# Whole-row Wq loading and splitting in the prologue, and a redistribution of the last pair's softmax scaling, probability transposes and oT low parts between GpSimd and the Vector engine

A Trainium2 kernel in raw Bass, reviewed for correctness before it was run.

## The reference

~~~python
import numpy as np
import jax
import jax.numpy as jnp
def _softmax(x, axis=-1):
    return jax.nn.softmax(x, axis=axis)
def _gelu(x):
    return jax.nn.gelu(x, approximate=True)
def _silu(x):
    return jax.nn.silu(x)
def _sigmoid(x):
    return jax.nn.sigmoid(x)
def _layernorm(x, axis=-1, eps=1e-05):
    m = jnp.mean(x, axis=axis, keepdims=True)
    v = jnp.var(x, axis=axis, keepdims=True)
    return (x - m) / jnp.sqrt(v + eps)
def _scatter_add(tgt, idx, src, axis=0):
    return tgt.at[idx].add(src)
def _segment_sum(src, seg, n):
    return jax.ops.segment_sum(src, seg, n)
kernel_name = 'mk_adj_resnorm_d1_adj_r2_b193d0'
def setup_inputs(seed: int=0):
    np.random.seed(seed)
    _w = jnp.asarray
    def _rec_inputs():
        import jax
        import jax.numpy as jnp
        _gk = jax.random.key(seed)
        x = 7.22e-05 + 1 * jax.random.normal(jax.random.fold_in(_gk, 1), (128, 64, 512), jnp.float32)
        _w = (1.0 + jnp.arange(64, dtype=jnp.float32)) ** (-0.5)
        _w = _w / _w.mean()
        _pij = jnp.clip(0.125 * _w[:, None] * _w[None, :], 0.0, 1.0)
        _a = jax.random.uniform(jax.random.fold_in(_gk, 2), (128, 64, 64)) < _pij
        _a = jnp.logical_or(_a, jnp.eye(64, dtype=bool))
        adj = _a.astype(jnp.int32)
        return (x, adj)
    x, adj = _rec_inputs()
    def _L0_gnn_setup():
        import jax, jax.numpy as jnp
        import numpy as np
        import math
        D_MODEL = 512
        N_HEADS = 16
        D_HEAD = D_MODEL // N_HEADS
        B, S = (4, 1024)
        key = jax.random.key(seed)
        ks = jax.random.split(key, 10)
        x = jax.random.normal(ks[0], (B, S, D_MODEL), dtype=jnp.float32)
        mask = jax.random.randint(ks[1], (B, S, S), 0, 2, dtype=jnp.int32)
        eye = jnp.eye(S, dtype=jnp.int32)[None]
        mask = jnp.maximum(mask, eye)
        std = 1.0 / math.sqrt(D_MODEL)
        Wq = jax.random.normal(ks[2], (D_MODEL, D_MODEL), dtype=jnp.float32) * std
        Wk = jax.random.normal(ks[3], (D_MODEL, D_MODEL), dtype=jnp.float32) * std
        Wv = jax.random.normal(ks[4], (D_MODEL, D_MODEL), dtype=jnp.float32) * std
        Wo = jax.random.normal(ks[5], (D_MODEL, D_MODEL), dtype=jnp.float32) * std
        bq = jnp.zeros((D_MODEL,), dtype=jnp.float32)
        bk = jnp.zeros((D_MODEL,), dtype=jnp.float32)
        bv = jnp.zeros((D_MODEL,), dtype=jnp.float32)
        bo = jnp.zeros((D_MODEL,), dtype=jnp.float32)
        return {'x': x, 'mask': mask, 'Wq': Wq, 'bq': bq, 'Wk': Wk, 'bk': bk, 'Wv': Wv, 'bv': bv, 'Wo': Wo, 'bo': bo}
    _L0_gnn_all = _L0_gnn_setup()
    _L0_gnn_in = {k: v for k, v in _L0_gnn_all.items() if k in ('Wq', 'bq', 'Wk', 'bk', 'Wv', 'bv', 'Wo', 'bo')}
    del _L0_gnn_all
    return {'x': x, 'adj': adj, 'L0_gnn_Wq': _L0_gnn_in['Wq'], 'L0_gnn_bq': _L0_gnn_in['bq'], 'L0_gnn_Wk': _L0_gnn_in['Wk'], 'L0_gnn_bk': _L0_gnn_in['bk'], 'L0_gnn_Wv': _L0_gnn_in['Wv'], 'L0_gnn_bv': _L0_gnn_in['bv'], 'L0_gnn_Wo': _L0_gnn_in['Wo'], 'L0_gnn_bo': _L0_gnn_in['bo']}
def reference(x, adj, L0_gnn_Wq, L0_gnn_bq, L0_gnn_Wk, L0_gnn_bk, L0_gnn_Wv, L0_gnn_bv, L0_gnn_Wo, L0_gnn_bo):
    import jax
    import jax.numpy as jnp
    def _L0_gnn_ref(x, mask, Wq, bq, Wk, bk, Wv, bv, Wo, bo):
        import jax, jax.numpy as jnp
        import numpy as np
        import math
        D_MODEL = 512
        N_HEADS = 16
        D_HEAD = D_MODEL // N_HEADS
        B, S = (4, 1024)
        b, s, _ = x.shape
        scale = 1.0 / math.sqrt(D_HEAD)
        def heads(t):
            return t.reshape(b, s, N_HEADS, D_HEAD).transpose(0, 2, 1, 3)
        q = heads(x @ Wq + bq)
        k = heads(x @ Wk + bk)
        v = heads(x @ Wv + bv)
        scores = jnp.einsum('bhqd,bhkd->bhqk', q, k) * scale
        scores = jnp.where(mask[:, None] == 0, -jnp.inf, scores)
        attn = jax.nn.softmax(scores, axis=-1)
        out = jnp.einsum('bhqk,bhkd->bhqd', attn, v)
        out = out.transpose(0, 2, 1, 3).reshape(b, s, D_MODEL)
        return out @ Wo + bo
    x = _layernorm(x + _L0_gnn_ref(x, adj, L0_gnn_Wq, L0_gnn_bq, L0_gnn_Wk, L0_gnn_bk, L0_gnn_Wv, L0_gnn_bv, L0_gnn_Wo, L0_gnn_bo), axis=-1)
    return x
_drawn_inputs = setup_inputs
def setup_inputs(seed=0):
    import zlib
    import numpy as np
    out = dict(_drawn_inputs(seed))
    spreads = {'L0_gnn_bq': (0.0, 0.1),
     'L0_gnn_bk': (0.0, 0.1),
     'L0_gnn_bv': (0.0, 0.1),
     'L0_gnn_bo': (0.0, 0.1)}
    factors = {}
    for name, (base, spread) in spreads.items():
        noise = np.random.default_rng([zlib.crc32(name.encode()), seed]).standard_normal(out[name].shape)
        drawn = base * np.exp(spread * noise) if base else spread * noise
        out[name] = jnp.asarray(drawn.astype(out[name].dtype))
    for name, factor in factors.items():
        out[name] = (out[name] * factor).astype(out[name].dtype)
    return out
~~~

## The kernel before

This version passed the check below.

~~~python
import concourse.bass as bass
from concourse import mybir
from contextlib import ExitStack
def graph_attention_layernorm(nc, xT, adjP, bias_cols, identity_in, x, Wq, Wk, Wv, Wo, bo, out):
    F32 = mybir.dt.float32
    F32R = mybir.dt.float32r
    I32 = mybir.dt.int32
    ALU = mybir.AluOpType
    ACT = mybir.ActivationFunctionType
    AX = mybir.AxisListType
    BATCHES, NODES, D = x.shape
    HEADS = 16
    DH = D // HEADS
    P = 128
    CH = D // P
    HC = P // DH
    PAIRS = BATCHES // 2
    GP = 4
    GN = GP * P
    SCALE = float(DH) ** -0.5
    NEG = -1.0e30
    EPS = 1e-5
    V_LAG, S_LAG, T_LAG = 3, 4, 5
    O_LAG, N_LAG = 6, 7
    AHEAD = 4
    STEPS = PAIRS + N_LAG
    LAST_TWO = PAIRS + O_LAG - 2
    RB = 4
    VB = 4
    TURN = 8
    LOOP_END = PAIRS - TURN
    HALVES = ((0, CH // 2), (CH // 2, CH))
    x_v = x.rearrange("b n d -> (b n) d")
    out_v = out.rearrange("b n d -> (b n) d")
    ctx = ExitStack()
    with ctx:
        def sb(name, shape, dt=F32):
            return ctx.enter_context(nc.sbuf_tensor(name, shape, dt))
        def pb(name, shape):
            return ctx.enter_context(nc.psum_tensor(name, shape, F32))
        def sem(name):
            return ctx.enter_context(nc.semaphore(name))
        w_hi = {n: sb(f"w{n}_hi", [P, CH, D], F32R) for n in "qkvo"}
        w_lo = {n: sb(f"w{n}_lo", [P, CH, D], F32R) for n in "qkvo"}
        w_stage = sb("w_stage", [P, 2, CH, D])
        x_raw = sb("x_raw", [P, 2, CH, P])
        x_hi = sb("x_hi", [P, 2, CH, GN], F32R)
        x_lo = sb("x_lo", [P, 2, CH, GN], F32R)
        qT = sb("qT", [P, 2, CH, GN])
        kT = sb("kT", [P, 2, CH, GN])
        v_sb = sb("v_sb", [P, VB, D])
        k_diag = sb("k_diag", [P, 2, CH, 2, HC, NODES])
        scores = sb("scores", [P, 2, HEADS, NODES])
        probsT = sb("probsT", [P, HEADS, 2, NODES])
        oT = sb("oT", [P, CH, 2, NODES])
        oT_hi = sb("oT_hi", [P, CH, P], F32R)
        oT_lo = sb("oT_lo", [P, CH, P], F32R)
        resid = sb("resid", [P, RB, D])
        bo_rows = sb("bo_rows", [P, D])
        biases = sb("biases", [P, 3, CH])
        bq_col, bk_col, bv_col = (biases[:, i, :] for i in range(3))
        adj_sb = sb("adj_sb", [P, GP, NODES], I32)
        no_edge = sb("no_edge", [P, GP, NODES])
        row_max = sb("row_max", [P, 2, HEADS])
        row_sum = sb("row_sum", [P, 2, HEADS])
        row_inv = sb("row_inv", [P, 2, HEADS])
        stats = sb("stats", [P, nc.vector.BN_STATS_DIM])
        mean_var = sb("mean_var", [P, 2, 2])
        var_eps = sb("var_eps", [P, 1])
        rstd = sb("rstd", [P, 2])
        minus_half = sb("minus_half", [P, 1])
        identity = sb("identity", [P, P])
        ps_v = pb("ps_v", [P, D])
        ps_qk = [pb(f"ps_qk{i}", [P, GN]) for i in range(2)]
        ps_out = [pb(f"ps_out{i}", [P, D]) for i in range(2)]
        ps_scores = pb("ps_scores", [P, HEADS, NODES])
        ps_oT = pb("ps_oT", [P, CH, 2, NODES])
        x_first_in = [sem(f"x_first_in{c}") for c in range(CH)]
        wq_first_in = [sem(f"wq_first_in{c}") for c in range(CH)]
        wq_rest_in = sem("wq_rest_in")
        weights_in = {n: sem(f"weights_in_{n}") for n in "kvo"}
        biases_in = sem("biases_in")
        identity_loaded = sem("identity_loaded")
        bo_in = sem("bo_in")
        x_raw_in = [sem(f"x_raw_in{i}") for i in range(2)]
        adj_in = sem("adj_in")
        resid_in = [sem(f"resid_in{i}") for i in range(RB)]
        stored = [sem(f"stored{i}") for i in range(RB)]
        half_ready = sem("half_ready")
        k_diag_zero = sem("k_diag_zero")
        probsT_zero = sem("probsT_zero")
        w_hi_ready = sem("w_hi_ready")
        w_vo_hi_ready = sem("w_vo_hi_ready")
        w_lo_ready = sem("w_lo_ready")
        x_hi_ready = sem("x_hi_ready")
        x_lo_ready = sem("x_lo_ready")
        v_done = sem("v_done")
        v_ready = sem("v_ready")
        qk_done = [sem(f"qk{i}_done") for i in range(2)]
        qk_out = [sem(f"qk{i}_out") for i in range(2)]
        k_diag_ready = sem("k_diag_ready")
        scores_done = sem("scores_done")
        no_edge_ready = sem("no_edge_ready")
        scores_masked = sem("scores_masked")
        max_ready = sem("max_ready")
        shifted = sem("shifted")
        exp_ready = sem("exp_ready")
        sum_ready = sem("sum_ready")
        inv_ready = sem("inv_ready")
        probs_ready = sem("probs_ready")
        probsT_ready = sem("probsT_ready")
        attended = sem("attended")
        oT_ready = sem("oT_ready")
        oT_hi_ready = sem("oT_hi_ready")
        oT_lo_ready = sem("oT_lo_ready")
        oT_part_ready = sem("oT_part_ready")
        oT_hi_part_ready = sem("oT_hi_part_ready")
        oT_lo_part_ready = sem("oT_lo_part_ready")
        oT_lo_last_ready = sem("oT_lo_last_ready")
        projected = sem("projected")
        resid_biased = sem("resid_biased")
        y_ready = sem("y_ready")
        stats_ready = sem("stats_ready")
        mean_var_ready = sem("mean_var_ready")
        var_eps_ready = sem("var_eps_ready")
        rstd_ready = sem("rstd_ready")
        normed = sem("normed")
        waits_passed = {e: sem(f"waits_passed{i}") for i, e in enumerate((nc.gpsimd, nc.vector))}
        block = ctx.enter_context(nc.Block())
        def steps(engine, step):
            for s in range(TURN):
                step(s, s)
            with engine.Fori(1, LOOP_END // TURN) as turn:
                for j in range(TURN):
                    step(turn * TURN + j, TURN + j)
            for s in range(LOOP_END, STEPS):
                step(s, s)
        def has_pair(r, lag):
            return 0 <= r - lag < PAIRS
        def wait(engine, semaphore, value):
            if not isinstance(value, int) or value > 0:
                engine.wait_ge(semaphore, value)
        def wait_apart(engine, semaphore, value):
            wait(engine, semaphore, value)
            if not isinstance(value, int):
                engine.sem_inc(waits_passed[engine], 1)
        def qk_chunk(r, i):
            u = 2 * (r % GP) + i
            return "qk"[u // CH], u % CH
        x_first = scores[:].rearrange("p a h k -> p (a h k)").rearrange("p (c n) -> p c n", n=GN)
        WQ_PARTS = slice(0, 2 * P), slice(2 * P, D)
        staged = {"q": qT[:, 1], "k": kT[:, 1], "v": w_stage[:, 0], "o": w_stage[:, 1]}
        @block.sync
        def _(sp):
            def load_x(s, r):
                sp.dma_start(x_raw[:, r % 2], xT[:, bass.ds(s, 1)].rearrange("p t c n -> p (t c) n")
                             ).then_inc(x_raw_in[r % 2], 16)
            for c in range(CH):
                sp.dma_start(x_first[:, c, :].rearrange("p (t n) -> p t n", n=P), xT[:, 0:GP, c, :]).then_inc(x_first_in[c], 16)
                sp.dma_start(staged["q"][:, c, WQ_PARTS[0]],
                             Wq[c * P:(c + 1) * P, WQ_PARTS[0]]).then_inc(wq_first_in[c], 16)
            sp.dma_start(staged["q"][:, :, WQ_PARTS[1]],
                         Wq.rearrange("(c p) n -> p c n", p=P)[:, :, WQ_PARTS[1]]).then_inc(wq_rest_in, 16)
            sp.dma_start(biases[:], bias_cols).then_inc(biases_in, 16)
            for t in range(AHEAD, AHEAD + 2):
                load_x(t, t)
            sp.dma_start(staged["k"], Wk.rearrange("(c p) n -> p c n", p=P)).then_inc(weights_in["k"], 16)
            sp.dma_start(bo_rows[:], bo.partition_broadcast(P)).then_inc(bo_in, 16)
            for n, w in (("v", Wv), ("o", Wo)):
                sp.dma_start(staged[n], w.rearrange("(c p) n -> p c n", p=P)).then_inc(weights_in[n], 16)
            sp.dma_start(adj_sb[:], adjP[:, 0:GP, :]).then_inc(adj_in, 16)
            sp.dma_start(identity[:], identity_in).then_inc(identity_loaded, 16)
            def step(s, r):
                if r % GP == 0 and has_pair(r, S_LAG) and r < PAIRS:
                    sp.wait_ge(scores_masked, s - S_LAG + 1)
                    sp.dma_start(adj_sb[:], adjP[:, bass.ds(s, GP), :]).then_inc(adj_in, 16)
                if r + AHEAD + 2 < PAIRS:
                    sp.wait_ge(x_lo_ready, s + AHEAD + 1)
                    load_x(s + AHEAD + 2, r)
                if r < RB:
                    sp.dma_start(resid[:, r, :], x_v[r * P:(r + 1) * P, :]).then_inc(resid_in[r], 16)
                if has_pair(r, N_LAG):
                    buf = (r - N_LAG) % RB
                    sp.wait_ge(normed, s - N_LAG + 1)
                    sp.dma_start(out_v[bass.ds((s - N_LAG) * P, P), :],
                                 resid[:, buf, :]).then_inc(stored[buf], 16)
                    if has_pair(r + RB, N_LAG):
                        sp.wait_ge(stored[buf], (s - N_LAG - buf) * (16 // RB) + 16)
                        sp.dma_start(resid[:, buf, :],
                                     x_v[bass.ds((s - N_LAG + RB) * P, P), :]).then_inc(resid_in[buf], 16)
            steps(sp, step)
            for i in range(RB):
                sp.wait_ge(stored[i], 16 * (PAIRS // RB))
        @block.gpsimd
        def _(pool):
            nc.gpsimd.memset(minus_half[:], -0.5).then_inc(half_ready, 1)
            for c in range(CH):
                pool.wait_ge(x_hi_ready, c + 1)
                nc.gpsimd.tensor_tensor(x_lo[:, 0, c, :], x_first[:, c, :], x_hi[:, 0, c, :].bitcast(F32),
                                        ALU.subtract).then_inc(x_lo_ready, 1)
            nc.gpsimd.memset(k_diag[:], 0.0).then_inc(k_diag_zero, 1)
            nc.gpsimd.memset(probsT[:], 0.0).then_inc(probsT_zero, 1)
            pool.wait_ge(bo_in, 16)
            pool.wait_ge(half_ready, 1)
            def step(s, r):
                par = r % 2
                if PAIRS <= r < LAST_TWO:
                    for i, (c0, c1) in enumerate(HALVES):
                        pool.wait_ge(oT_hi_part_ready, 2 * (s - PAIRS) + i + 1)
                        nc.gpsimd.tensor_tensor(oT_lo[:, c0:c1], oT[:, c0:c1].rearrange("p c b q -> p c (b q)"),
                                                oT_hi[:, c0:c1].bitcast(F32),
                                                ALU.subtract).then_inc(oT_lo_part_ready, 1)
                elif r < PAIRS and has_pair(r, O_LAG):
                    pool.wait_ge(oT_hi_ready, s - O_LAG + 1)
                    nc.gpsimd.tensor_tensor(oT_lo[:], oT[:].rearrange("p c b q -> p c (b q)"),
                                            oT_hi[:].bitcast(F32), ALU.subtract).then_inc(oT_lo_ready, 1)
                if r + AHEAD < PAIRS:
                    gpar, n = (r // GP + 1) % 2, slice(r % GP * P, (r % GP + 1) * P)
                    pool.wait_ge(x_hi_ready, s + AHEAD + 1)
                    nc.gpsimd.tensor_tensor(x_lo[:, gpar, :, n], x_raw[:, par], x_hi[:, gpar, :, n].bitcast(F32),
                                            ALU.subtract).then_inc(x_lo_ready, 1)
                if has_pair(r, S_LAG):
                    pool.wait_ge(max_ready, s - S_LAG + 1)
                    nc.gpsimd.tensor_tensor(scores[:, par], scores[:, par],
                                            row_max[:, par, :].unsqueeze(2).to_broadcast([P, HEADS, NODES]),
                                            ALU.subtract).then_inc(shifted, 1)
                if has_pair(r, T_LAG):
                    buf = (r - T_LAG) % RB
                    pool.wait_ge(resid_in[buf], (s - T_LAG - buf) * (16 // RB) + 16)
                    nc.gpsimd.tensor_tensor(resid[:, buf, :], resid[:, buf, :], bo_rows[:],
                                            ALU.add).then_inc(resid_biased, 1)
                if has_pair(r, S_LAG):
                    pool.wait_ge(inv_ready, s - S_LAG + 1)
                    nc.gpsimd.tensor_tensor(scores[:, par], scores[:, par],
                                            row_inv[:, par, :].unsqueeze(2).to_broadcast([P, HEADS, NODES]),
                                            ALU.mult).then_inc(probs_ready, 1)
                if has_pair(r, O_LAG):
                    pool.wait_ge(var_eps_ready, s - O_LAG + 1)
                    nc.gpsimd.tensor_tensor(rstd[:, par:par + 1], var_eps[:], minus_half[:],
                                            ALU.pow).then_inc(rstd_ready, 1)
            steps(pool, step)
        @block.scalar
        def _(act):
            for c in range(CH):
                act.wait_ge(x_first_in[c], 16)
                nc.scalar.copy(x_hi[:, 0, c, :], x_first[:, c, :]).then_inc(x_hi_ready, 1)
                act.wait_ge(wq_first_in[c], 16)
                nc.scalar.copy(w_hi["q"][:, c, WQ_PARTS[0]], staged["q"][:, c, WQ_PARTS[0]]).then_inc(w_hi_ready, 1)
            act.wait_ge(wq_rest_in, 16)
            for c in range(CH):
                nc.scalar.copy(w_hi["q"][:, c, WQ_PARTS[1]], staged["q"][:, c, WQ_PARTS[1]]).then_inc(w_hi_ready, 1)
            act.wait_ge(biases_in, 16)
            def qk_to_sbuf(s, r, i):
                gpar = (r // GP) % 2
                kind, m = qk_chunk(r, i)
                dst, bias = (qT, bq_col) if kind == "q" else (kT, bk_col)
                act.wait_ge(qk_done[i], s + 1)
                nc.scalar.activation(dst[:, gpar, m, :], ps_qk[i][:], ACT.Identity,
                                     bias=bias[:, m:m + 1]).then_inc(qk_out[i], 1)
            def spread_keys(s, r):
                par, gpar, j = r % 2, ((r - S_LAG) // GP) % 2, r % GP
                if j == 0:
                    act.wait_ge(qk_out[1], s)
                if r == S_LAG:
                    act.wait_ge(k_diag_zero, 1)
                wait(act, scores_done, s - S_LAG - 1)
                for h in range(HC):
                    q = slice(h * DH, (h + 1) * DH)
                    last = nc.scalar.copy(
                        k_diag[q, par, :, :, h, :],
                        kT[q, gpar, :, j * P:(j + 1) * P].rearrange("p c (b k) -> p c b k", b=2))
                last.then_inc(k_diag_ready, 1)
            def step(s, r):
                par = r % 2
                if r == 1:
                    act.wait_ge(weights_in["k"], 16)
                    for c in range(CH):
                        nc.scalar.copy(w_hi["k"][:, c, :], staged["k"][:, c, :]).then_inc(w_hi_ready, 1)
                if has_pair(r, S_LAG):
                    act.wait_ge(v_done, s - S_LAG + 1)
                    wait(act, attended, s - S_LAG - VB + 1)
                    nc.scalar.copy(v_sb[:, (r - S_LAG) % VB, :], ps_v[:]).then_inc(v_ready, 1)
                if r >= PAIRS and has_pair(r, O_LAG):
                    act.wait_ge(attended, s - O_LAG + 1)
                    for i, (c0, c1) in enumerate(HALVES):
                        for c in range(c0, c1):
                            last = nc.scalar.activation(oT[:, c], ps_oT[:, c], ACT.Identity, bias=bv_col[:, c:c + 1])
                        last.then_inc(oT_part_ready, 1)
                        act.wait_ge(oT_part_ready, 2 * (s - PAIRS) + i + 1)
                        nc.scalar.copy(oT_hi[:, c0:c1], oT[:, c0:c1].rearrange("p c b q -> p c (b q)")
                                       ).then_inc(oT_hi_part_ready, 1)
                if r < PAIRS and has_pair(r, O_LAG):
                    act.wait_ge(oT_ready, s - O_LAG + 1)
                    nc.scalar.copy(oT_hi[:], oT[:].rearrange("p c b q -> p c (b q)")).then_inc(oT_hi_ready, 1)
                if r + AHEAD < PAIRS:
                    gpar, n = (r // GP + 1) % 2, slice(r % GP * P, (r % GP + 1) * P)
                    act.wait_ge(x_raw_in[par], (s - par) * 8 + 16)
                    nc.scalar.copy(x_hi[:, gpar, :, n], x_raw[:, par]).then_inc(x_hi_ready, 1)
                if has_pair(r + 1, S_LAG) and (r + 1) % GP != 0:
                    spread_keys(s + 1, r + 1)
                if r < PAIRS:
                    qk_to_sbuf(s, r, 0)
                if has_pair(r, S_LAG):
                    act.wait_ge(shifted, s - S_LAG + 1)
                    nc.scalar.activation(scores[:, par], scores[:, par], ACT.Exp, scale=SCALE).then_inc(exp_ready, 1)
                if r < PAIRS:
                    qk_to_sbuf(s, r, 1)
                if has_pair(r + 1, S_LAG) and (r + 1) % GP == 0:
                    spread_keys(s + 1, r + 1)
            steps(act, step)
        @block.vector
        def _(dve):
            for i, part in enumerate(WQ_PARTS):
                for c in range(CH):
                    dve.wait_ge(w_hi_ready, CH * i + c + 1)
                    nc.vector.tensor_tensor(w_lo["q"][:, c, part], staged["q"][:, c, part],
                                            w_hi["q"][:, c, part].bitcast(F32), ALU.subtract).then_inc(w_lo_ready, 1)
            for i, n in enumerate("kvo"):
                dve.wait_ge(weights_in[n], 16)
                if n in "vo":
                    for c in range(CH):
                        nc.vector.tensor_copy(w_hi[n][:, c, :], staged[n][:, c, :]).then_inc(w_vo_hi_ready, 1)
                for c in range(CH):
                    if n == "k":
                        dve.wait_ge(w_hi_ready, 2 * CH + c + 1)
                    else:
                        dve.wait_ge(w_vo_hi_ready, CH * (i - 1) + c + 1)
                    nc.vector.tensor_tensor(w_lo[n][:, c, :], staged[n][:, c, :], w_hi[n][:, c, :].bitcast(F32),
                                            ALU.subtract).then_inc(w_lo_ready, 1)
            dve.wait_ge(biases_in, 16)
            def step(s, r):
                par = r % 2
                if r < PAIRS and has_pair(r, O_LAG):
                    dve.wait_ge(attended, s - O_LAG + 1)
                    nc.vector.tensor_tensor(oT[:], ps_oT[:],
                                            bv_col.unsqueeze(2).unsqueeze(3).to_broadcast([P, CH, 2, NODES]),
                                            ALU.add).then_inc(oT_ready, 1)
                if r >= LAST_TWO and has_pair(r, O_LAG):
                    for i, (c0, c1) in enumerate(HALVES):
                        dve.wait_ge(oT_hi_part_ready, 2 * (s - PAIRS) + i + 1)
                        nc.vector.tensor_tensor(oT_lo[:, c0:c1], oT[:, c0:c1].rearrange("p c b q -> p c (b q)"),
                                                oT_hi[:, c0:c1].bitcast(F32),
                                                ALU.subtract).then_inc(oT_lo_last_ready, 1)
                if has_pair(r, S_LAG):
                    j = r % GP
                    if j == 0:
                        dve.wait_ge(adj_in, (s - S_LAG) * 4 + 16)
                        nc.vector.tensor_scalar(no_edge[:], adj_sb[:], 0, NEG, ALU.is_equal,
                                                ALU.mult).then_inc(no_edge_ready, 1)
                        dve.wait_ge(no_edge_ready, s // GP)
                    dve.wait_ge(scores_done, s - S_LAG + 1)
                    nc.vector.tensor_tensor(scores[:, par], ps_scores[:],
                                            no_edge[:, j:j + 1, :].to_broadcast([P, HEADS, NODES]),
                                            ALU.add).then_inc(scores_masked, 1)
                    dve.wait_ge(scores_masked, s - S_LAG + 1)
                    nc.vector.reduce_max(row_max[:, par, :], scores[:, par], AX.X).then_inc(max_ready, 1)
                if has_pair(r, N_LAG):
                    dve.wait_ge(rstd_ready, s - N_LAG + 1)
                    buf = (r - N_LAG) % RB
                    y = ps_out[1 - par][:] if r - N_LAG + O_LAG >= PAIRS else resid[:, buf, :]
                    nc.vector.tensor_scalar(resid[:, buf, :], y, mean_var[:, 1 - par, 0:1],
                                            rstd[:, 1 - par:2 - par], ALU.subtract, ALU.mult).then_inc(normed, 1)
                if has_pair(r, T_LAG):
                    if r == T_LAG:
                        dve.wait_ge(probsT_zero, 1)
                    if r >= PAIRS:
                        dve.wait_ge(attended, s - T_LAG)
                    dve.wait_ge(probs_ready, s - T_LAG + 1)
                    for b in range(2):
                        for qh in range(2):
                            for kh in range(2):
                                src, dst = b * NODES + qh * DH, b * NODES + kh * DH
                                last = nc.vector.transpose(
                                    probsT[dst:dst + DH, :, b, qh * DH:(qh + 1) * DH],
                                    scores[src:src + DH, 1 - par, :, kh * DH:(kh + 1) * DH])
                    last.then_inc(probsT_ready, 1)
                if has_pair(r, S_LAG):
                    dve.wait_ge(exp_ready, s - S_LAG + 1)
                    nc.vector.reduce_sum(row_sum[:, par, :], scores[:, par], AX.X).then_inc(sum_ready, 1)
                    dve.wait_ge(sum_ready, s - S_LAG + 1)
                    nc.vector.reciprocal(row_inv[:, par, :], row_sum[:, par, :]).then_inc(inv_ready, 1)
                if has_pair(r, O_LAG):
                    buf = (r - O_LAG) % RB
                    dve.wait_ge(projected, s - O_LAG + 1)
                    if r < PAIRS:
                        dve.wait_ge(resid_biased, s - O_LAG + 1)
                        nc.vector.tensor_tensor(resid[:, buf, :], ps_out[par][:], resid[:, buf, :],
                                                ALU.add).then_inc(y_ready, 1)
                        dve.wait_ge(y_ready, s - O_LAG + 1)
                        nc.vector.bn_stats(stats[:], resid[:, buf, :]).then_inc(stats_ready, 1)
                    else:
                        nc.vector.bn_stats(stats[:], ps_out[par][:]).then_inc(stats_ready, 1)
                    wait_apart(dve, stats_ready, s - O_LAG + 1)
                    nc.vector.bn_aggr(mean_var[:, par, :], stats[:]).then_inc(mean_var_ready, 1)
                    dve.wait_ge(mean_var_ready, s - O_LAG + 1)
                    nc.vector.tensor_scalar(var_eps[:], mean_var[:, par, 1:2], EPS, None,
                                            ALU.add).then_inc(var_eps_ready, 1)
            steps(dve, step)
        @block.tensor
        def _(pe):
            def split_matmuls(dst, lhs, rhs, ready=lambda c: None, start=True):
                for c in range(CH):
                    ready(c)
                    (l_hi, l_lo), (r_hi, r_lo) = lhs(c), rhs(c)
                    nc.tensor.matmul(dst, l_hi, r_hi, start=start and c == 0, stop=False)
                    nc.tensor.matmul(dst, l_hi, r_lo, start=False, stop=False)
                    last = nc.tensor.matmul(dst, l_lo, r_hi, start=False, stop=(c == CH - 1))
                return last
            def project_qk(s, r, i):
                gpar = (r // GP) % 2
                kind, m = qk_chunk(r, i)
                cols = slice(m * P, (m + 1) * P)
                def ready(c):
                    if kind == "q" and r < GP:
                        pe.wait_ge(w_lo_ready, CH * r + c + 1)
                        pe.wait_ge(x_lo_ready, c + 1)
                    if kind == "k" and r < GP:
                        pe.wait_ge(w_lo_ready, 2 * CH + c + 1)
                split_matmuls(ps_qk[i][:], lambda c: (w_hi[kind][:, c, cols], w_lo[kind][:, c, cols]),
                              lambda c: (x_hi[:, gpar, c, :], x_lo[:, gpar, c, :]), ready).then_inc(qk_done[i], 1)
            def step(s, r):
                par = r % 2
                def score(lag):
                    gpar, j = ((r - lag) // GP) % 2, (r - lag) % GP
                    pe.wait_ge(k_diag_ready, s - lag + 1)
                    wait(pe, scores_masked, s - lag)
                    for c in range(CH):
                        for b in range(2):
                            n0 = j * P + b * NODES
                            last = nc.tensor.matmul(
                                ps_scores[b * NODES:(b + 1) * NODES, c * HC:(c + 1) * HC, :],
                                qT[:, gpar, c, n0:n0 + NODES], k_diag[:, (r - lag) % 2, c, b, :, :],
                                start=True, stop=True)
                    last.then_inc(scores_done, 1)
                def project_out():
                    def ready(c):
                        if r < PAIRS and c == 0:
                            pe.wait_ge(oT_lo_ready, s - O_LAG + 1)
                        if r >= PAIRS and c * 2 % CH == 0:
                            if r < LAST_TWO:
                                pe.wait_ge(oT_lo_part_ready, 2 * (s - PAIRS) + c * 2 // CH + 1)
                            else:
                                pe.wait_ge(oT_lo_last_ready, 2 * (s - LAST_TWO) + c * 2 // CH + 1)
                    if r == O_LAG:
                        pe.wait_ge(w_lo_ready, 5 * CH)
                    if r < PAIRS + 2:
                        wait(pe, y_ready, s - O_LAG - 1)
                    else:
                        pe.wait_ge(normed, s - O_LAG - 1)
                    if r >= PAIRS:
                        pe.wait_ge(identity_loaded, 16)
                        pe.wait_ge(resid_biased, s - O_LAG + 1)
                        nc.tensor.matmul(ps_out[par][:], identity[:], resid[:, (r - O_LAG) % RB, :], start=True, stop=False)
                    split_matmuls(ps_out[par][:], lambda c: (oT_hi[:, c, :], oT_lo[:, c, :]),
                                  lambda c: (w_hi["o"][:, c, :], w_lo["o"][:, c, :]), ready,
                                  start=r < PAIRS).then_inc(projected, 1)
                def project_v():
                    gpar, j = ((r - V_LAG) // GP) % 2, (r - V_LAG) % GP
                    if r == V_LAG:
                        pe.wait_ge(w_lo_ready, 4 * CH)
                    wait(pe, v_ready, s - V_LAG)
                    n = slice(j * P, (j + 1) * P)
                    split_matmuls(ps_v[:], lambda c: (x_hi[:, gpar, c, n], x_lo[:, gpar, c, n]),
                                  lambda c: (w_hi["v"][:, c, :], w_lo["v"][:, c, :])).then_inc(v_done, 1)
                if has_pair(r, S_LAG) and r <= PAIRS:
                    score(S_LAG)
                if r < PAIRS:
                    if r and r % GP == 0:
                        pe.wait_ge(x_lo_ready, s + GP)
                    wait(pe, qk_out[0], s)
                    project_qk(s, r, 0)
                elif has_pair(r, V_LAG):
                    project_v()
                if has_pair(r, O_LAG):
                    project_out()
                if r >= PAIRS and has_pair(r + 1, S_LAG):
                    score(S_LAG - 1)
                if r < PAIRS:
                    wait(pe, qk_out[1], s)
                    project_qk(s, r, 1)
                    if has_pair(r, V_LAG):
                        project_v()
                if has_pair(r, T_LAG):
                    pe.wait_ge(probsT_ready, s - T_LAG + 1)
                    pe.wait_ge(v_ready, s - T_LAG + 1)
                    if r < PAIRS:
                        wait(pe, oT_ready, s - T_LAG)
                    else:
                        pe.wait_ge(oT_part_ready, 2 * (s - PAIRS + 1))
                    for h in range(HEADS):
                        quad, c = h % HC, h // HC
                        last = nc.tensor.matmul(ps_oT[quad * DH:(quad + 1) * DH, c, :, :],
                                                v_sb[:, (r - T_LAG) % VB, h * DH:(h + 1) * DH], probsT[:, h, :, :],
                                                start=True, stop=True)
                    last.then_inc(attended, 1)
            steps(pe, step)
_P, _PAIR = 128, 2
def kernel(**inputs):
    import numpy as np
    import concourse.bacc as bacc
    from concourse.bass_utils import run_bass_kernel_spmd
    nc = bacc.Bacc("TRN2", target_bir_lowering=False, num_devices=1)
    x, adj = np.asarray(inputs["x"]), np.asarray(inputs["adj"])
    batches, nodes, d = x.shape
    pairs = batches // _PAIR
    arrays = {
        "in_xT": np.ascontiguousarray(x.reshape(pairs, _P, d // _P, _P).transpose(3, 0, 2, 1)),
        "in_adj": np.ascontiguousarray(adj.reshape(pairs, _P, nodes).transpose(1, 0, 2)),
        "in_bias_cols": np.ascontiguousarray(np.stack(
            [np.asarray(inputs[f"L0_gnn_b{n}"]).reshape(d // _P, _P) for n in "qkv"]).transpose(2, 0, 1)),
        "in_identity": np.eye(_P, dtype=np.float32),
        "in_x": np.ascontiguousarray(x),
    }
    for name in ("Wq", "Wk", "Wv", "Wo", "bo"):
        arrays[f"in_{name}"] = np.ascontiguousarray(inputs[f"L0_gnn_{name}"])
    aps = [nc.dram_tensor(k, a.shape, mybir.dt.from_np(a.dtype), kind="ExternalInput").ap()
           for k, a in arrays.items()]
    out = nc.dram_tensor("out", x.shape, mybir.dt.float32, kind="ExternalOutput").ap()
    graph_attention_layernorm(nc, *aps, out)
    r = run_bass_kernel_spmd(nc, [arrays], core_ids=[0])
    return r.results[0]["out"]
~~~

## The change

The prologue loads each 128-row chunk of Wq in one DMA and splits it into high and low parts in one pass per chunk, so `w_lo_ready` counts four per weight matrix. In the drain, the Vector engine multiplies the last pair's probabilities by the reciprocal row sums itself and transposes them in the same step, saving a trip through GpSimd and one step of delay. GpSimd now computes `oT_lo` for every drain step but the last, which leaves the Vector engine free for that work.

~~~diff
--- before.py
+++ after.py
@@ -23,9 +23,9 @@
     V_LAG, S_LAG, T_LAG = 3, 4, 5
     O_LAG, N_LAG = 6, 7
     AHEAD = 4
     STEPS = PAIRS + N_LAG
-    LAST_TWO = PAIRS + O_LAG - 2
+    LAST_S, LAST_T, LAST_O = (PAIRS - 1 + lag for lag in (S_LAG, T_LAG, O_LAG))
     RB = 4
     VB = 4
     TURN = 8
     LOOP_END = PAIRS - TURN
@@ -75,10 +75,9 @@
         ps_out = [pb(f"ps_out{i}", [P, D]) for i in range(2)]
         ps_scores = pb("ps_scores", [P, HEADS, NODES])
         ps_oT = pb("ps_oT", [P, CH, 2, NODES])
         x_first_in = [sem(f"x_first_in{c}") for c in range(CH)]
-        wq_first_in = [sem(f"wq_first_in{c}") for c in range(CH)]
-        wq_rest_in = sem("wq_rest_in")
+        wq_in = [sem(f"wq_in{c}") for c in range(CH)]
         weights_in = {n: sem(f"weights_in_{n}") for n in "kvo"}
         biases_in = sem("biases_in")
         identity_loaded = sem("identity_loaded")
         bo_in = sem("bo_in")
@@ -107,8 +106,9 @@
         exp_ready = sem("exp_ready")
         sum_ready = sem("sum_ready")
         inv_ready = sem("inv_ready")
         probs_ready = sem("probs_ready")
+        last_probs_ready = sem("last_probs_ready")
         probsT_ready = sem("probsT_ready")
         attended = sem("attended")
         oT_ready = sem("oT_ready")
         oT_hi_ready = sem("oT_hi_ready")
@@ -147,21 +147,17 @@
         def qk_chunk(r, i):
             u = 2 * (r % GP) + i
             return "qk"[u // CH], u % CH
         x_first = scores[:].rearrange("p a h k -> p (a h k)").rearrange("p (c n) -> p c n", n=GN)
-        WQ_PARTS = slice(0, 2 * P), slice(2 * P, D)
         staged = {"q": qT[:, 1], "k": kT[:, 1], "v": w_stage[:, 0], "o": w_stage[:, 1]}
         @block.sync
         def _(sp):
             def load_x(s, r):
                 sp.dma_start(x_raw[:, r % 2], xT[:, bass.ds(s, 1)].rearrange("p t c n -> p (t c) n")
                              ).then_inc(x_raw_in[r % 2], 16)
             for c in range(CH):
                 sp.dma_start(x_first[:, c, :].rearrange("p (t n) -> p t n", n=P), xT[:, 0:GP, c, :]).then_inc(x_first_in[c], 16)
-                sp.dma_start(staged["q"][:, c, WQ_PARTS[0]],
-                             Wq[c * P:(c + 1) * P, WQ_PARTS[0]]).then_inc(wq_first_in[c], 16)
-            sp.dma_start(staged["q"][:, :, WQ_PARTS[1]],
-                         Wq.rearrange("(c p) n -> p c n", p=P)[:, :, WQ_PARTS[1]]).then_inc(wq_rest_in, 16)
+                sp.dma_start(staged["q"][:, c, :], Wq[c * P:(c + 1) * P, :]).then_inc(wq_in[c], 16)
             sp.dma_start(biases[:], bias_cols).then_inc(biases_in, 16)
             for t in range(AHEAD, AHEAD + 2):
                 load_x(t, t)
             sp.dma_start(staged["k"], Wk.rearrange("(c p) n -> p c n", p=P)).then_inc(weights_in["k"], 16)
@@ -203,9 +199,9 @@
             pool.wait_ge(bo_in, 16)
             pool.wait_ge(half_ready, 1)
             def step(s, r):
                 par = r % 2
-                if PAIRS <= r < LAST_TWO:
+                if PAIRS <= r < LAST_O:
                     for i, (c0, c1) in enumerate(HALVES):
                         pool.wait_ge(oT_hi_part_ready, 2 * (s - PAIRS) + i + 1)
                         nc.gpsimd.tensor_tensor(oT_lo[:, c0:c1], oT[:, c0:c1].rearrange("p c b q -> p c (b q)"),
                                                 oT_hi[:, c0:c1].bitcast(F32),
@@ -228,9 +224,9 @@
                     buf = (r - T_LAG) % RB
                     pool.wait_ge(resid_in[buf], (s - T_LAG - buf) * (16 // RB) + 16)
                     nc.gpsimd.tensor_tensor(resid[:, buf, :], resid[:, buf, :], bo_rows[:],
                                             ALU.add).then_inc(resid_biased, 1)
-                if has_pair(r, S_LAG):
+                if has_pair(r, S_LAG) and r != LAST_S:
                     pool.wait_ge(inv_ready, s - S_LAG + 1)
                     nc.gpsimd.tensor_tensor(scores[:, par], scores[:, par],
                                             row_inv[:, par, :].unsqueeze(2).to_broadcast([P, HEADS, NODES]),
                                             ALU.mult).then_inc(probs_ready, 1)
@@ -243,13 +239,10 @@
         def _(act):
             for c in range(CH):
                 act.wait_ge(x_first_in[c], 16)
                 nc.scalar.copy(x_hi[:, 0, c, :], x_first[:, c, :]).then_inc(x_hi_ready, 1)
-                act.wait_ge(wq_first_in[c], 16)
-                nc.scalar.copy(w_hi["q"][:, c, WQ_PARTS[0]], staged["q"][:, c, WQ_PARTS[0]]).then_inc(w_hi_ready, 1)
-            act.wait_ge(wq_rest_in, 16)
-            for c in range(CH):
-                nc.scalar.copy(w_hi["q"][:, c, WQ_PARTS[1]], staged["q"][:, c, WQ_PARTS[1]]).then_inc(w_hi_ready, 1)
+                act.wait_ge(wq_in[c], 16)
+                nc.scalar.copy(w_hi["q"][:, c, :], staged["q"][:, c, :]).then_inc(w_hi_ready, 1)
             act.wait_ge(biases_in, 16)
             def qk_to_sbuf(s, r, i):
                 gpar = (r // GP) % 2
                 kind, m = qk_chunk(r, i)
@@ -309,34 +302,48 @@
                     spread_keys(s + 1, r + 1)
             steps(act, step)
         @block.vector
         def _(dve):
-            for i, part in enumerate(WQ_PARTS):
-                for c in range(CH):
-                    dve.wait_ge(w_hi_ready, CH * i + c + 1)
-                    nc.vector.tensor_tensor(w_lo["q"][:, c, part], staged["q"][:, c, part],
-                                            w_hi["q"][:, c, part].bitcast(F32), ALU.subtract).then_inc(w_lo_ready, 1)
-            for i, n in enumerate("kvo"):
-                dve.wait_ge(weights_in[n], 16)
+            for i, n in enumerate("qkvo"):
+                if n == "k":
+                    dve.wait_ge(weights_in["k"], 16)
                 if n in "vo":
+                    dve.wait_ge(weights_in[n], 16)
                     for c in range(CH):
                         nc.vector.tensor_copy(w_hi[n][:, c, :], staged[n][:, c, :]).then_inc(w_vo_hi_ready, 1)
                 for c in range(CH):
-                    if n == "k":
-                        dve.wait_ge(w_hi_ready, 2 * CH + c + 1)
+                    if n in "qk":
+                        dve.wait_ge(w_hi_ready, CH * i + c + 1)
                     else:
-                        dve.wait_ge(w_vo_hi_ready, CH * (i - 1) + c + 1)
+                        dve.wait_ge(w_vo_hi_ready, CH * (i - 2) + c + 1)
                     nc.vector.tensor_tensor(w_lo[n][:, c, :], staged[n][:, c, :], w_hi[n][:, c, :].bitcast(F32),
                                             ALU.subtract).then_inc(w_lo_ready, 1)
             dve.wait_ge(biases_in, 16)
+            def transpose_probs(s, r):
+                if r == T_LAG:
+                    dve.wait_ge(probsT_zero, 1)
+                if r >= PAIRS:
+                    dve.wait_ge(attended, s - T_LAG)
+                if r == LAST_T:
+                    dve.wait_ge(last_probs_ready, 1)
+                else:
+                    dve.wait_ge(probs_ready, s - T_LAG + 1)
+                for b in range(2):
+                    for qh in range(2):
+                        for kh in range(2):
+                            src, dst = b * NODES + qh * DH, b * NODES + kh * DH
+                            last = nc.vector.transpose(
+                                probsT[dst:dst + DH, :, b, qh * DH:(qh + 1) * DH],
+                                scores[src:src + DH, (r - T_LAG) % 2, :, kh * DH:(kh + 1) * DH])
+                last.then_inc(probsT_ready, 1)
             def step(s, r):
                 par = r % 2
                 if r < PAIRS and has_pair(r, O_LAG):
                     dve.wait_ge(attended, s - O_LAG + 1)
                     nc.vector.tensor_tensor(oT[:], ps_oT[:],
                                             bv_col.unsqueeze(2).unsqueeze(3).to_broadcast([P, CH, 2, NODES]),
                                             ALU.add).then_inc(oT_ready, 1)
-                if r >= LAST_TWO and has_pair(r, O_LAG):
+                if r == LAST_O:
                     for i, (c0, c1) in enumerate(HALVES):
                         dve.wait_ge(oT_hi_part_ready, 2 * (s - PAIRS) + i + 1)
                         nc.vector.tensor_tensor(oT_lo[:, c0:c1], oT[:, c0:c1].rearrange("p c b q -> p c (b q)"),
                                                 oT_hi[:, c0:c1].bitcast(F32),
@@ -359,27 +366,21 @@
                     buf = (r - N_LAG) % RB
                     y = ps_out[1 - par][:] if r - N_LAG + O_LAG >= PAIRS else resid[:, buf, :]
                     nc.vector.tensor_scalar(resid[:, buf, :], y, mean_var[:, 1 - par, 0:1],
                                             rstd[:, 1 - par:2 - par], ALU.subtract, ALU.mult).then_inc(normed, 1)
-                if has_pair(r, T_LAG):
-                    if r == T_LAG:
-                        dve.wait_ge(probsT_zero, 1)
-                    if r >= PAIRS:
-                        dve.wait_ge(attended, s - T_LAG)
-                    dve.wait_ge(probs_ready, s - T_LAG + 1)
-                    for b in range(2):
-                        for qh in range(2):
-                            for kh in range(2):
-                                src, dst = b * NODES + qh * DH, b * NODES + kh * DH
-                                last = nc.vector.transpose(
-                                    probsT[dst:dst + DH, :, b, qh * DH:(qh + 1) * DH],
-                                    scores[src:src + DH, 1 - par, :, kh * DH:(kh + 1) * DH])
-                    last.then_inc(probsT_ready, 1)
+                if has_pair(r, T_LAG) and r != LAST_T:
+                    transpose_probs(s, r)
                 if has_pair(r, S_LAG):
                     dve.wait_ge(exp_ready, s - S_LAG + 1)
                     nc.vector.reduce_sum(row_sum[:, par, :], scores[:, par], AX.X).then_inc(sum_ready, 1)
                     dve.wait_ge(sum_ready, s - S_LAG + 1)
                     nc.vector.reciprocal(row_inv[:, par, :], row_sum[:, par, :]).then_inc(inv_ready, 1)
+                if r == LAST_S:
+                    dve.wait_ge(inv_ready, PAIRS)
+                    nc.vector.tensor_tensor(scores[:, par], scores[:, par],
+                                            row_inv[:, par, :].unsqueeze(2).to_broadcast([P, HEADS, NODES]),
+                                            ALU.mult).then_inc(last_probs_ready, 1)
+                    transpose_probs(LAST_T, LAST_T)
                 if has_pair(r, O_LAG):
                     buf = (r - O_LAG) % RB
                     dve.wait_ge(projected, s - O_LAG + 1)
                     if r < PAIRS:
@@ -411,12 +412,12 @@
                 kind, m = qk_chunk(r, i)
                 cols = slice(m * P, (m + 1) * P)
                 def ready(c):
                     if kind == "q" and r < GP:
-                        pe.wait_ge(w_lo_ready, CH * r + c + 1)
+                        pe.wait_ge(w_lo_ready, c + 1)
                         pe.wait_ge(x_lo_ready, c + 1)
                     if kind == "k" and r < GP:
-                        pe.wait_ge(w_lo_ready, 2 * CH + c + 1)
+                        pe.wait_ge(w_lo_ready, CH + c + 1)
                 split_matmuls(ps_qk[i][:], lambda c: (w_hi[kind][:, c, cols], w_lo[kind][:, c, cols]),
                               lambda c: (x_hi[:, gpar, c, :], x_lo[:, gpar, c, :]), ready).then_inc(qk_done[i], 1)
             def step(s, r):
                 par = r % 2
@@ -436,14 +437,14 @@
                     def ready(c):
                         if r < PAIRS and c == 0:
                             pe.wait_ge(oT_lo_ready, s - O_LAG + 1)
                         if r >= PAIRS and c * 2 % CH == 0:
-                            if r < LAST_TWO:
+                            if r < LAST_O:
                                 pe.wait_ge(oT_lo_part_ready, 2 * (s - PAIRS) + c * 2 // CH + 1)
                             else:
-                                pe.wait_ge(oT_lo_last_ready, 2 * (s - LAST_TWO) + c * 2 // CH + 1)
+                                pe.wait_ge(oT_lo_last_ready, c * 2 // CH + 1)
                     if r == O_LAG:
-                        pe.wait_ge(w_lo_ready, 5 * CH)
+                        pe.wait_ge(w_lo_ready, 4 * CH)
                     if r < PAIRS + 2:
                         wait(pe, y_ready, s - O_LAG - 1)
                     else:
                         pe.wait_ge(normed, s - O_LAG - 1)
@@ -456,9 +457,9 @@
                                   start=r < PAIRS).then_inc(projected, 1)
                 def project_v():
                     gpar, j = ((r - V_LAG) // GP) % 2, (r - V_LAG) % GP
                     if r == V_LAG:
-                        pe.wait_ge(w_lo_ready, 4 * CH)
+                        pe.wait_ge(w_lo_ready, 3 * CH)
                     wait(pe, v_ready, s - V_LAG)
                     n = slice(j * P, (j + 1) * P)
                     split_matmuls(ps_v[:], lambda c: (x_hi[:, gpar, c, n], x_lo[:, gpar, c, n]),
                                   lambda c: (w_hi["v"][:, c, :], w_lo["v"][:, c, :])).then_inc(v_done, 1)
~~~

## The check

The check is the build for the chip, then a run in the instruction-level simulator with its race detector on. The run must end, and the outputs must be finite and agree with the reference within bounds. The ways it can end:

A. it passes
B. a data race: two accesses to the same memory (SBUF, PSUM or DRAM) that nothing orders, a PSUM bank conflict among them
C. a semaphore race: a wait that different increments can meet, or an increment or clear that is not ordered with a wait and can change what the wait sees
D. deadlock or hang: instructions wait on each other for ever, whether the build finds the cycle, the simulator stops, or the run times out
E. NaN or inf turns up in an output or on the way
F. wrong values: finite, but they differ from the reference by more than the check allows
G. a read of memory that was never written or still holds another tile's data, or an access out of bounds
H. the build refuses the kernel: no space, an operand or instruction that the hardware rules do not allow, or a check of the builder such as low-precision accumulation
I. the chip stops the program with an error

## The review, before the run

With 64 pairs, `STEPS` = 71, `LAST_S` = 67, `LAST_T` = 68 and `LAST_O` = 69. The rolled loop passes r = 8..15, so none of the new special cases on r applies there. The loop body is unchanged, because `(r - T_LAG) % 2` equals the old `1 - par` (T_LAG is odd).

**Vector step 67, the new chain.** This place deserves the least trust.
- The order is mask, max, norm of pair 60, transposes of pair 62, sum, reciprocal, multiply, transposes of pair 63.
- The multiply follows `wait_ge(exp_ready, 64)`, `sum_ready` 64 and `wait_ge(inv_ready, PAIRS)`. Those cover ACT's write of `scores[:, 1]`, the earlier read by `reduce_sum`, and `row_inv`.
- The transposes wait for `last_probs_ready` 1. That wait is needed: the Trainium skill's VectorE page says program order alone does not make a same-engine read-after-write safe.
- The source is `scores[:, (68-5)%2]` = `scores[:, 1]`, the half just scaled.
- `probsT` is overwritten after `attended` 63, when PE has finished reading pair 62.

**Can that early wait deadlock?** `attended` 63 comes from PE step 67, behind its `project_out`.
- `project_out` needs `normed` 60 (Vector step 66), `resid_biased` 62 (Pool step 66) and `oT_lo_part_ready` 7 and 8 (Pool step 67's first work). The last needs ACT step 67 after `attended` 62.
- The attention itself needs `probsT_ready` 63 (issued earlier in the same Vector step), `v_ready` 63 and `oT_part_ready` 8.
- None needs Vector work after the wait. Pool's step-67 `pow` waits for `var_eps_ready` 62, but its `oT_lo` work comes before that. There is no cycle.

**Counts.**
- `probs_ready` ends at 63, and its largest wait is 63, in Vector step 67.
- `probsT_ready` still reaches 64: step 68's ordinary call is skipped and the early call supplies it.
- `inv_ready` reaches 64; Pool no longer waits for 64.
- `oT_lo_part_ready` gets two per step over r = 64..68, so 10. PE waits for 9 and 10 at r = 68.
- `oT_lo_last_ready` gets 2 at r = 69. PE waits for `c * 2 // CH + 1`, which is 1 then 2.

**`oT`, `oT_hi`, `oT_lo` at the new handover.**
- ACT rewrites `oT` and `oT_hi` at r = 69 after `attended` 64. PE issues that attention after `project_out` of step 68, which waited for Pool's counts 9 and 10. Pool has therefore finished reading.
- Vector's `oT_lo` write at r = 69 waits for `oT_hi_part_ready` 11 and 12. The same chain puts it after Pool's write and after PE's read at step 68.
- Pool's write at r = 68 is behind `attended` 63, hence behind PE's read at step 67.

**Other drain buffers.**
- `ps_out[0]` is rewritten at r = 68 after `normed` 61, from Vector step 67. `ps_out[1]` is rewritten at r = 69 after `normed` 62.
- Vector's `var_eps` rewrite at step 67 follows `rstd_ready` 61. Pool's `rstd[:, 1]` write at step 67 follows `var_eps_ready` 62, after Vector's read at step 66.
- `row_inv[:, 1]` is rewritten at step 67. Pool's last read of it, for pair 61, is covered by `probs_ready` 62 at Vector step 66.

**Prologue.**
- Each `wq_in[c]` gets one DMA of 16.
- `w_hi_ready` is 1..4 for q and 5..8 for k, matching `CH * i + c + 1`.
- `w_vo_hi_ready` matches `CH * (i - 2) + c + 1`.
- `w_lo_ready` is 4, 8, 12 and 16. PE waits for `c + 1`, `CH + c + 1`, `3 * CH` and `4 * CH`.
- Vector reads staged Wq after `w_hi_ready`, which ACT raises only after `wq_in[c]`.
- Staging in `qT[:, 1]` and `kT[:, 1]` is overwritten at r = 4 and r = 6 after `qk_done`. PE had already waited for `w_lo_ready` 8 at r = 2, so all staged reads are over.
- ACT's k copies at r = 1 need PE step 0, which needs only `w_lo_ready` 4 and `x_lo_ready` 4, so the prologue does not block.

**Legality and space.** Buffers and PSUM's eight banks are unchanged. Five semaphores replace five. The Vector multiply has both SBUF inputs at partition 0, so the different-quadrant hazard on the same skill page does not arise. No reference to `WQ_PARTS`, `LAST_TWO` or the old semaphores remains.

**Numerics.** It is the same arithmetic on a different engine. The fp32 hi/lo split is unchanged.

Chances: A 95%, B 2%, C 0.5%, D 1%, E 0.3%, F 0.5%, G 0.2%, H 0.4%, I 0.1%.

Forecast: A

## The result

The version passed the check.

## Why

The version passed the build, the run, the race detector and the value check. Step numbers below are the unrolled values of r, with `PAIRS` = 64.

**The new chain in Vector step 67.** The multiply by `row_inv` follows `dve.wait_ge(exp_ready, s - S_LAG + 1)`, which is 64, then `sum_ready` 64, then `dve.wait_ge(inv_ready, PAIRS)`. The transposes follow `dve.wait_ge(last_probs_ready, 1)`. Each hand-over inside the engine therefore has a semaphore.

The call is `transpose_probs(LAST_T, LAST_T)`, so every index inside comes from 68. The wait on `attended` is for 63 and the source half is `(68 - 5) % 2` = 1. Passing 67 would have waited for `attended` 62 only, taken the `probs_ready` branch and read `scores[:, 0]`. Pair 62 would then have been transposed a second time into `probsT`, and pair 63 never.

**The early wait on `attended` 63.** In code order, Vector issues pair 62's transposes (`probsT_ready` 63) before this wait. PE's attention for pair 62 stands in its step 67, after `project_out`. Besides the prologue's `identity_loaded`, that step needs `normed` 60, `resid_biased` 62, `oT_lo_part_ready` 8, `oT_part_ready` 8, `v_ready` 63 and `probsT_ready` 63. All come from Vector instructions before the wait, or from ACT and Pool work that does not depend on what follows it. Putting the early call before the ordinary call of step 67 would have hung: the wait would then stand ahead of the transposes that PE needs.

**The skipped work.** `if has_pair(r, S_LAG) and r != LAST_S:` takes Pool out of pair 63's multiply, so `probs_ready` ends at 63. The `r == LAST_T` branch never asks it for 64. With the skip but without that branch, Vector would wait for ever. `if has_pair(r, T_LAG) and r != LAST_T:` keeps the transposes from being done twice.

**`oT_lo` changes hands at step 69.** Pool writes it at steps 64 to 68, giving 10 increments of `oT_lo_part_ready`. PE's largest wait on that semaphore is 10, at step 68. Vector writes at step 69 after `oT_hi_part_ready` 11 and 12. ACT raises those only after `attended` 64, which PE issues after consuming Pool's last halves. PE then waits for `oT_lo_last_ready` 1 and 2, and Vector raises exactly two.

**Prologue counts.** `w_lo_ready` now ends at 16, in blocks of four for q, k, v and o. PE's thresholds 4, 8, 12 and 16 are met. Three old constants would have hung:
- `5 * CH` asks for 20 of 16.
- `2 * CH + c + 1` on `w_hi_ready` asks for 9 of 8.
- `CH * (i - 1)` with the new enumeration asks `w_vo_hi_ready` for 5 when Vector has issued four.

`4 * CH` left in `project_v` would only have waited longer.

**What is not settled.** No version with one of these waits left out is shown, so the slips above are reasoned from the code and not run. No time is shown, so whether the change saves time is open.

## On a chip

No run on a chip is shown. The Trainium skill's page "ScalarE: Activation LUTs" reports `Exp` off by up to 165 ULP as measured on trn2 over inputs in [1, 2), so agreement within the bounds on silicon, with the chip's own `Exp`, GpSimd `ALU.pow` and `F32R` rounding, remains not run. The order of accesses rests on semaphores in the code and on each engine's program order, which the code uses on a chip as well.

## The review in hindsight

The forecast was right. The deciding step was taking the new `attended` 63 wait in Vector step 67 and listing what PE's step 67 needs before it can raise that count, all but the prologue's `identity_loaded`. The review named the source of most items and said that none needs Vector work after the wait. That answered the deadlock question.

The second useful step was recounting `w_lo_ready`, `w_hi_ready` and `w_vo_hi_ready` against each new threshold, since the diff changed the totals of the first two and the threshold expressions of all three. The handover of `oT_lo` from Pool to Vector was also followed through PE, not assumed from the step numbers.

No wrong count was found on re-reading. The review did not say that the early call must stand after pair 62's ordinary transposes; it gives the order of the step and says that `probsT_ready` 63 is "issued earlier in the same Vector step". That code position is part of what keeps the wait free of a cycle.

## What to carry to other kernels

When work for the last trip is pulled one step forward, recompute its indices and waits for the step it belongs to. List what the producer of each awaited count still needs from the waiting engine, directly or through other engines, and check that it stands earlier in that engine's code.

When a batch size or an enumeration changes, write out the total of each semaphore and compare every threshold. One that is too high hangs if the total is short of it or if the increments it needs stand behind the wait, and otherwise delays. One that is too low lets the waiter through early.

When a buffer's writer moves to another engine, follow the chain of waits from the old writer's last use, and from the readers' last read of its data, to the new writer's first write.
